# Reordering the interleaved decoder schedule: key projection and output projection split into steps, layer-norm, token-spread and down-expert steps moved

A Trainium2 kernel in raw Bass, reviewed for correctness before it was run.

## The reference

~~~python
import numpy as np
import jax
import jax.numpy as jnp
def _softmax(x, axis=-1):
    return jax.nn.softmax(x, axis=axis)
def _gelu(x):
    return jax.nn.gelu(x, approximate=True)
def _silu(x):
    return jax.nn.silu(x)
def _sigmoid(x):
    return jax.nn.sigmoid(x)
def _layernorm(x, axis=-1, eps=1e-05):
    m = jnp.mean(x, axis=axis, keepdims=True)
    v = jnp.var(x, axis=axis, keepdims=True)
    return (x - m) / jnp.sqrt(v + eps)
def _scatter_add(tgt, idx, src, axis=0):
    return tgt.at[idx].add(src)
def _segment_sum(src, seg, n):
    return jax.ops.segment_sum(src, seg, n)
kernel_name = 'mk_decoder_preln_d1_seqx_r4_61b5e3'
def setup_inputs(seed: int=0):
    np.random.seed(seed)
    _w = jnp.asarray
    def _rec_inputs():
        import jax
        import jax.numpy as jnp
        _rk = jax.random.key(seed)
        x = 7.22e-05 + 1 * jax.random.normal(jax.random.fold_in(_rk, 1), (16, 256, 256), jnp.float32)
        _lenS = 256 - jax.random.randint(jax.random.fold_in(_rk, 7), (16,), 0, max(1, 256 // 4) + 1, jnp.int32)
        _lenS2 = 256 - jax.random.randint(jax.random.fold_in(_rk, 8), (16,), 0, max(1, 256 // 4) + 1, jnp.int32)
        _ctx_1024P = jax.random.normal(jax.random.fold_in(_rk, 11), (16, 16, 256), jnp.float32)
        _ctx_1024c = jax.random.dirichlet(jax.random.fold_in(_rk, 511), 0.3 * jnp.ones((16,), jnp.float32), (16, 256))
        _ctx_1024t = jnp.einsum('bsk,bkd->bsd', _ctx_1024c, _ctx_1024P)
        _ctx_1024t = _ctx_1024t * jax.lax.rsqrt(jnp.mean(jnp.square(_ctx_1024t)) + 1e-12) * 0.953939
        ctx_1024 = 4.13588e-05 + 0.999923 * (_ctx_1024t + 0.3 * jax.random.normal(jax.random.fold_in(_rk, 611), (16, 256, 256), jnp.float32))
        return (x, ctx_1024)
    x, ctx_1024 = _rec_inputs()
    def _L0_attn_setup():
        import jax, jax.numpy as jnp
        import numpy as np
        B, S, D = (4, 1024, 256)
        key = jax.random.key(seed)
        ks = jax.random.split(key, 7)
        scale = 1.0 / np.sqrt(D)
        return {'x': jax.random.normal(ks[0], (B, S, D), dtype=jnp.float32), 'Wk': jax.random.normal(ks[1], (D, D), dtype=jnp.float32) * scale, 'bk': jax.random.normal(ks[2], (D,), dtype=jnp.float32) * scale, 'Wv': jax.random.normal(ks[3], (D, D), dtype=jnp.float32) * scale, 'bv': jax.random.normal(ks[4], (D,), dtype=jnp.float32) * scale, 'Wq': jax.random.normal(ks[5], (D, D), dtype=jnp.float32) * scale, 'bq': jax.random.normal(ks[6], (D,), dtype=jnp.float32) * scale}
    _L0_attn_all = _L0_attn_setup()
    _L0_attn_in = {k: v for k, v in _L0_attn_all.items() if k in ('Wk', 'bk', 'Wv', 'bv', 'Wq', 'bq')}
    del _L0_attn_all
    def _L0_xattn_setup():
        import jax, jax.numpy as jnp
        import numpy as np
        import math
        NUM_HEADS = 16
        KEY_DIM = 64
        MODEL_DIM = 256
        NEG_INF = -1000000000.0
        def _get_slopes(n):
            def pow2_slopes(n):
                start = 2 ** (-2 ** (-(math.log2(n) - 3)))
                return [start * start ** i for i in range(n)]
            if math.log2(n).is_integer():
                s = pow2_slopes(n)
            else:
                c = 2 ** math.floor(math.log2(n))
                s = pow2_slopes(c) + pow2_slopes(2 * c)[0::2][:n - c]
            return jnp.asarray(s, dtype=jnp.float32)
        key = jax.random.key(seed)
        ks = jax.random.split(key, 11)
        B, S, D = (4, 512, MODEL_DIM)
        P = NUM_HEADS * KEY_DIM
        sd = 1.0 / math.sqrt(D)
        return {'query': jax.random.normal(ks[0], (B, S, D), jnp.float32), 'key': jax.random.normal(ks[1], (B, S, D), jnp.float32), 'value': jax.random.normal(ks[2], (B, S, D), jnp.float32), 'Wq': jax.random.normal(ks[3], (D, P), jnp.float32) * sd, 'bq': jnp.zeros((P,), jnp.float32), 'Wk': jax.random.normal(ks[4], (D, P), jnp.float32) * sd, 'bk': jnp.zeros((P,), jnp.float32), 'Wv': jax.random.normal(ks[5], (D, P), jnp.float32) * sd, 'bv': jnp.zeros((P,), jnp.float32), 'Wo': jax.random.normal(ks[6], (P, D), jnp.float32) * (1.0 / math.sqrt(P)), 'bo': jnp.zeros((D,), jnp.float32)}
    _L0_xattn_all = _L0_xattn_setup()
    _L0_xattn_in = {k: v for k, v in _L0_xattn_all.items() if k in ('Wq', 'bq', 'Wk', 'bk', 'Wv', 'bv', 'Wo', 'bo')}
    del _L0_xattn_all
    def _L0_ffn_setup():
        import jax, jax.numpy as jnp
        import numpy as np
        D_MODEL = 256
        D1, D2 = (32, 32)
        F1, F2 = (64, 64)
        E = 64
        TOP_K = 2
        def kmoe(x_flat, W_router, A, B, scale, bias, d_in1, d_in2, d_out1, d_out2, top_k):
            logits = x_flat @ W_router.T
            vals, idx = jax.lax.top_k(logits, top_k)
            probs = jax.nn.softmax(vals, axis=-1)
            xs = x_flat.reshape(-1, d_in1, d_in2)
            Ag = A[idx]
            Bg = B[idx]
            Y = jnp.einsum('nkoi,nij,nkpj->nkop', Ag, xs, Bg)
            out = jnp.einsum('nkop,nk->nop', Y, probs).reshape(-1, d_out1 * d_out2)
            return out * scale + bias
        key = jax.random.key(seed)
        ks = jax.random.split(key, 12)
        s = 0.02
        return {'x': jax.random.normal(ks[0], (4, 512, D_MODEL), dtype=jnp.float32), 'W_up': jax.random.normal(ks[1], (E, D1 * D2), dtype=jnp.float32) * s, 'A_up': jax.random.normal(ks[2], (E, F1, D1), dtype=jnp.float32) * s, 'B_up': jax.random.normal(ks[3], (E, F2, D2), dtype=jnp.float32) * s, 'scale_up': jnp.ones((1,), dtype=jnp.float32), 'bias_up': jnp.zeros((F1 * F2,), dtype=jnp.float32), 'W_down': jax.random.normal(ks[4], (E, F1 * F2), dtype=jnp.float32) * s, 'A_down': jax.random.normal(ks[5], (E, D1, F1), dtype=jnp.float32) * s, 'B_down': jax.random.normal(ks[6], (E, D2, F2), dtype=jnp.float32) * s, 'scale_down': jnp.ones((1,), dtype=jnp.float32), 'bias_down': jnp.zeros((D1 * D2,), dtype=jnp.float32)}
    _L0_ffn_all = _L0_ffn_setup()
    _L0_ffn_in = {k: v for k, v in _L0_ffn_all.items() if k in ('W_up', 'A_up', 'B_up', 'scale_up', 'bias_up', 'W_down', 'A_down', 'B_down', 'scale_down', 'bias_down')}
    del _L0_ffn_all
    return {'x': x, 'ctx_1024': ctx_1024, 'L0_attn_Wk': _L0_attn_in['Wk'], 'L0_attn_bk': _L0_attn_in['bk'], 'L0_attn_Wv': _L0_attn_in['Wv'], 'L0_attn_bv': _L0_attn_in['bv'], 'L0_attn_Wq': _L0_attn_in['Wq'], 'L0_attn_bq': _L0_attn_in['bq'], 'L0_xattn_Wq': _L0_xattn_in['Wq'], 'L0_xattn_bq': _L0_xattn_in['bq'], 'L0_xattn_Wk': _L0_xattn_in['Wk'], 'L0_xattn_bk': _L0_xattn_in['bk'], 'L0_xattn_Wv': _L0_xattn_in['Wv'], 'L0_xattn_bv': _L0_xattn_in['bv'], 'L0_xattn_Wo': _L0_xattn_in['Wo'], 'L0_xattn_bo': _L0_xattn_in['bo'], 'L0_ffn_W_up': _L0_ffn_in['W_up'], 'L0_ffn_A_up': _L0_ffn_in['A_up'], 'L0_ffn_B_up': _L0_ffn_in['B_up'], 'L0_ffn_scale_up': _L0_ffn_in['scale_up'], 'L0_ffn_bias_up': _L0_ffn_in['bias_up'], 'L0_ffn_W_down': _L0_ffn_in['W_down'], 'L0_ffn_A_down': _L0_ffn_in['A_down'], 'L0_ffn_B_down': _L0_ffn_in['B_down'], 'L0_ffn_scale_down': _L0_ffn_in['scale_down'], 'L0_ffn_bias_down': _L0_ffn_in['bias_down']}
def reference(x, ctx_1024, L0_attn_Wk, L0_attn_bk, L0_attn_Wv, L0_attn_bv, L0_attn_Wq, L0_attn_bq, L0_xattn_Wq, L0_xattn_bq, L0_xattn_Wk, L0_xattn_bk, L0_xattn_Wv, L0_xattn_bv, L0_xattn_Wo, L0_xattn_bo, L0_ffn_W_up, L0_ffn_A_up, L0_ffn_B_up, L0_ffn_scale_up, L0_ffn_bias_up, L0_ffn_W_down, L0_ffn_A_down, L0_ffn_B_down, L0_ffn_scale_down, L0_ffn_bias_down):
    import jax
    import jax.numpy as jnp
    def _L0_attn_ref(x, Wk, bk, Wv, bv, Wq, bq):
        import jax, jax.numpy as jnp
        import numpy as np
        B, S, D = (4, 1024, 256)
        k = jnp.fft.fft(x @ Wk.T + bk)
        v = jnp.fft.fft(x @ Wv.T + bv)
        q = jnp.fft.fft(x @ Wq.T + bq)
        inv_q = jnp.conj(q)
        kv = jnp.cumsum(k * v, axis=1)
        queried = kv * inv_q
        nrm = jnp.sqrt(jnp.sum(jnp.abs(queried) ** 2, axis=-1, keepdims=True))
        queried = queried / (1e-09 + nrm)
        d = x.shape[-1]
        return jnp.real(jnp.fft.ifft(queried)) / np.sqrt(d).astype(np.float32)
    def _L0_xattn_ref(query, key, value, Wq, bq, Wk, bk, Wv, bv, Wo, bo):
        import jax, jax.numpy as jnp
        import numpy as np
        import math
        NUM_HEADS = 16
        KEY_DIM = 64
        MODEL_DIM = 256
        NEG_INF = -1000000000.0
        def _get_slopes(n):
            def pow2_slopes(n):
                start = 2 ** (-2 ** (-(math.log2(n) - 3)))
                return [start * start ** i for i in range(n)]
            if math.log2(n).is_integer():
                s = pow2_slopes(n)
            else:
                c = 2 ** math.floor(math.log2(n))
                s = pow2_slopes(c) + pow2_slopes(2 * c)[0::2][:n - c]
            return jnp.asarray(s, dtype=jnp.float32)
        B, S, _ = query.shape
        H, Kd = (NUM_HEADS, KEY_DIM)
        def split_heads(x):
            return x.reshape(B, S, H, Kd).transpose(0, 2, 1, 3)
        q = split_heads(query @ Wq + bq)
        k = split_heads(key @ Wk + bk)
        v = split_heads(value @ Wv + bv)
        logits = jnp.einsum('bhqd,bhkd->bhqk', q, k) / jnp.sqrt(jnp.float32(Kd))
        i = jnp.arange(S)[:, None]
        j = jnp.arange(S)[None, :]
        causal = jnp.where(i >= j, 0.0, NEG_INF).astype(jnp.float32)
        rel = (i - j).astype(jnp.float32)
        slopes = _get_slopes(H)
        alibi = slopes[:, None, None] * rel
        logits = logits + causal[None, None, :, :] + alibi[None, :, :, :]
        weights = jax.nn.softmax(logits, axis=-1)
        attn = jnp.einsum('bhqk,bhkd->bhqd', weights, v)
        concat = attn.transpose(0, 2, 1, 3).reshape(B, S, H * Kd)
        return concat @ Wo + bo
    def _L0_ffn_ref(x, W_up, A_up, B_up, scale_up, bias_up, W_down, A_down, B_down, scale_down, bias_down):
        import jax, jax.numpy as jnp
        import numpy as np
        D_MODEL = 256
        D1, D2 = (32, 32)
        F1, F2 = (64, 64)
        E = 64
        TOP_K = 2
        def kmoe(x_flat, W_router, A, B, scale, bias, d_in1, d_in2, d_out1, d_out2, top_k):
            logits = x_flat @ W_router.T
            vals, idx = jax.lax.top_k(logits, top_k)
            probs = jax.nn.softmax(vals, axis=-1)
            xs = x_flat.reshape(-1, d_in1, d_in2)
            Ag = A[idx]
            Bg = B[idx]
            Y = jnp.einsum('nkoi,nij,nkpj->nkop', Ag, xs, Bg)
            out = jnp.einsum('nkop,nk->nop', Y, probs).reshape(-1, d_out1 * d_out2)
            return out * scale + bias
        orig_shape = x.shape
        x_flat = x.reshape(-1, D1 * D2)
        h = kmoe(x_flat, W_up, A_up, B_up, scale_up, bias_up, D1, D2, F1, F2, TOP_K)
        h = jax.nn.gelu(h, approximate=False)
        y = kmoe(h, W_down, A_down, B_down, scale_down, bias_down, F1, F2, D1, D2, TOP_K)
        return y.reshape(*orig_shape[:-1], D_MODEL)
    x = x + _L0_attn_ref(_layernorm(x, axis=-1), L0_attn_Wk, L0_attn_bk, L0_attn_Wv, L0_attn_bv, L0_attn_Wq, L0_attn_bq)
    x = x + _L0_xattn_ref(_layernorm(x, axis=-1), ctx_1024, ctx_1024, L0_xattn_Wq, L0_xattn_bq, L0_xattn_Wk, L0_xattn_bk, L0_xattn_Wv, L0_xattn_bv, L0_xattn_Wo, L0_xattn_bo)
    x = x + _L0_ffn_ref(_layernorm(x, axis=-1), L0_ffn_W_up, L0_ffn_A_up, L0_ffn_B_up, L0_ffn_scale_up, L0_ffn_bias_up, L0_ffn_W_down, L0_ffn_A_down, L0_ffn_B_down, L0_ffn_scale_down, L0_ffn_bias_down)
    return x
_drawn_inputs = setup_inputs
def setup_inputs(seed=0):
    import zlib
    import numpy as np
    out = dict(_drawn_inputs(seed))
    spreads = {'L0_xattn_bq': (0.0, 0.321),
     'L0_xattn_bk': (0.0, 0.8),
     'L0_xattn_bv': (0.0, 0.1),
     'L0_xattn_bo': (0.0, 0.1),
     'L0_ffn_bias_up': (0.0, 0.8),
     'L0_ffn_bias_down': (0.0, 0.1)}
    factors = {'L0_attn_Wk': 8.0,
     'L0_attn_bk': 8.0,
     'L0_attn_Wv': 8.0,
     'L0_attn_bv': 8.0,
     'L0_attn_Wq': 8.0,
     'L0_attn_bq': 8.0,
     'L0_ffn_W_up': 8.0,
     'L0_ffn_A_up': 8.0,
     'L0_ffn_B_up': 8.0,
     'L0_ffn_W_down': 8.0,
     'L0_ffn_A_down': 8.0,
     'L0_ffn_B_down': 8.0}
    for name, (base, spread) in spreads.items():
        noise = np.random.default_rng([zlib.crc32(name.encode()), seed]).standard_normal(out[name].shape)
        drawn = base * np.exp(spread * noise) if base else spread * noise
        out[name] = jnp.asarray(drawn.astype(out[name].dtype))
    for name, factor in factors.items():
        out[name] = (out[name] * factor).astype(out[name].dtype)
    return out
~~~

## The kernel before

This version passed the check below.

Parts that the change does not touch are left out, as marked.

~~~python
import math
from contextlib import ExitStack
import numpy as np
import concourse.bass as bass
from concourse import mybir
F32 = mybir.dt.float32
I32 = mybir.dt.int32
U32 = mybir.dt.uint32
ALU = mybir.AluOpType
ACT = mybir.ActivationFunctionType
P = 128
BATCH, SEQ, DIM = 16, 256, 256
RT = SEQ // P
CT = DIM // P
HEADS, KEY = 16, 64
PAIRS = HEADS // 2
EXPERTS, TOPK = 64, 2
TOKENS = SEQ * DIM // 1024
D1, F1 = 32, 64
UP_TOK = P // D1
UP_GROUPS = TOKENS // UP_TOK
DN_TOK = 8
DN_GROUPS = TOKENS // DN_TOK
UP_SLOTS, DN_SLOTS = 4, 3
GROUPS = UP_GROUPS + DN_GROUPS
CHOOSERS = {"pool": {"up": range(0, 2), "dn": range(0, 0)},
            "dve": {"up": range(2, 5), "dn": range(0, 8)},
            "act": {"up": range(5, 8), "dn": range(8, 16)}}
LOADED = 4
CHOOSE_PARTS = 2
LN_EPS = 1e-5
BIG = 1.0e9
TOP = 3.0e38
# ... lines 34 to 43 left out
def decoder_layer(nc, t, out):
    ctx = ExitStack()
    with ctx:
        def sb(name, shape, dt=F32):
            return ctx.enter_context(nc.sbuf_tensor(name, shape, dt))
        def sem(name):
            return ctx.enter_context(nc.semaphore(name))
# ... lines 51 to 105 left out
        A_UP, B_UP = TOPK * UP_TOK * F1, TOPK * F1
        A_DN, B_DN = DN_TOK * TOPK * D1, DN_TOK // 2 * TOPK * D1
# ... lines 108 to 110 left out
        W = [sb(f"W{i}", [P, A_DN // 2]) for i in (0, 1)]
# ... lines 112 to 126 left out
        def bank(name):
            return ctx.enter_context(nc.psum_tensor(name, [P, 512], F32))
        TR, S0, S1, PT, O, FA, FB, G = (bank(n) for n in ("TR", "S0", "S1", "PT", "O", "FA", "FB", "G"))
        S, F, X = [S0, S1], [FA, FB], [O, TR]
# ... lines 131 to 164 left out
        FOURIER_LOADS = 6
        ATTN_LOADS = 10
        FFN_LOADS = 9
# ... lines 168 to 172 left out
        def share_of(name, layer):
            units = CHOOSERS[name][layer]
            return units, units.start * (UP_GROUPS if layer == "up" else DN_GROUPS)
        def fetch_offsets(held, kind, n, name):
            layer, g, step = ("up", n, 2 * F1) if n < UP_GROUPS else ("dn", n - UP_GROUPS, 2 * D1)
            if g % LOADED:
                return
# ... lines 180 to 184 left out
            for i, value in enumerate(values):
                later, unit = divmod(i, len(units))
                held[later, units[unit]] = value
        def choose_up(copy, held, g, units):
            to = chosen_up[g % UP_SLOTS]
            for unit in units:
                n, k = divmod(unit, TOPK)
                a, b = (k * UP_TOK + n) * F1, A_UP + k * F1
                dst = to[n * D1:(n + 1) * D1, a:a + F1]
# ... lines 194 to 197 left out
        def choose_dn(copy, held, g, units):
            to = chosen_dn[g % DN_SLOTS]
            for unit in units:
                n, k = divmod(unit, TOPK)
                u, half = n // 2, n % 2
                a, b = ((u * TOPK + k) * 2 + half) * D1, A_DN + (u * TOPK + k) * D1
                dst = to[half * F1:(half + 1) * F1, a:a + D1]
                dst = bass.AP(dst.tensor, dst.offset, [dst.ap[0], [b - a, 2], [1, D1]])
                src = experts_dn[:, bass.ds(held[g % LOADED, unit], 2 * D1)]
                last = copy(dst, src.rearrange("p (m c) -> p m c", m=2))
            return last
        def both_halves(run, eng):
            run(0, None)
            with eng.Fori(0, BATCH - 1) as c:
                run(c + 1, c)
            run(None, BATCH - 1)
        ORDER = [("ln3_stats", None), ("ln1_stats", None), ("ln3", None), ("k_proj", None), ("ln3_turn", None),
                 ("ln1", None), ("ln1_turn", None), ("logits_up", None), ("route_top_up", None), ("f_proj", None),
                 ("product_kv", None), ("route_up", None), ("choose", (0, 0)), ("cumulate", None), ("v_proj", 0),
                 ("choose", (1, 0)), ("product_q", None), ("v_proj", 1), ("choose", (2, 0))]
        beside_up = {0: [("v_proj", 2)], 1: [("v_proj", 3), ("Q", None)], 3: [("inverse", None)], 5: [("power", None)],
                     6: [("fpower", None)], 7: [("x1", None)], 8: [("ln2_stats", None)], 10: [("ln2", None)],
                     11: [("ln2_turn", None)], 14: [("q_proj", 0)], 16: [("q_proj", 1)]}
        for g in range(UP_GROUPS + 1):
            ORDER.append(("up", g))
            if g + 3 < UP_GROUPS:
                ORDER.append(("choose", (g + 3, 0)))
            ORDER += beside_up.get(g, [])
        ORDER += [("logits_dn", None), ("route_top_dn", None)]
        for i in range(HEADS + 5):
            ORDER.append(("head", i))
            if i == 0:
                ORDER += [("q_proj", 2), ("route_dn", None)]
            if i == 1:
                ORDER.append(("q_proj", 3))
            if i in (1, 3):
                ORDER.append(("choose", (UP_GROUPS, i // 2)))
            elif i >= 4 and (i - 4) // 2 < DN_GROUPS:
                g, second = divmod(i - 4, 2)
                if g + 1 < DN_GROUPS:
                    ORDER.append(("choose", (UP_GROUPS + g + 1, second)))
                ORDER.append(("dn_second" if second else "dn_first", g))
        ORDER += [("wo", None), ("final", None), ("wo_add", None)]
        FFN_STEPS = {"ln3_stats", "ln3", "ln3_turn", "x2_bias", "logits_up", "route_top_up", "route_up", "choose", "up",
                     "logits_dn", "route_top_dn", "route_dn", "dn_first", "dn_second", "final"}
        def go(steps, b, c):
            for name, n in ORDER:
                which = c if name in FFN_STEPS else b
                if which is None or name not in steps:
                    continue
                if n is None:
                    steps[name](which)
                else:
                    steps[name](which, n)
        @block.sync
        def _(sp):
            for dst, src in ((wnat[:, 0], t["Wk"]), (wnat[:, 1], t["Wv"]), (wnat[:, 2], t["Wq"]), (dft, t["dft"])):
                sp.dma_start(dst, src.rearrange("(j p) c -> p j c", p=P)).then_inc(fourier_tables, 16)
            sp.dma_start(bnat, t["b_fourier"]).then_inc(fourier_tables, 16)
            sp.dma_start(ident[:, :], t["ident"]).then_inc(fourier_tables, 16)
            def load(b):
                if not isinstance(b, int) or b > 0:
                    sp.wait_ge(x1_done, at(b, 2, 0))
                    sp.wait_ge(proj_done, at(b, 15, -4))
                sp.dma_start(x[:, :, :], t["x"][b].rearrange("(t p) c -> p t c", p=P)).then_inc(x_loaded, 16)
                sp.dma_start(ctxT[:, :, :], t["ctxT"][b].rearrange("(t p) s -> p t s", p=P)).then_inc(ctx_loaded, 16)
            def store(c):
                sp.wait_ge(out_ready, at(c, 1, 1))
# ... lines 266 to 271 left out
            sp.dma_start(bin_weight[:, :], t["bin_weight"]).then_inc(attn_tables, 16)
            for dst, name in ((wk, "xWk"), (wv, "xWv"), (wq, "xWq"), (wo, "xWo")):
                sp.dma_start(dst[:, :, :], t[name].rearrange("(j p) c -> p j c", p=P)).then_inc(attn_tables, 16)
            for dst, name in ((bq, "xbq"), (bk, "xbk"), (bv, "xbv")):
                sp.dma_start(dst[:, :], t[name]).then_inc(attn_tables, 16)
            sp.dma_start(bo_row, t["xbo"]).then_inc(attn_tables, 16)
# ... lines 278 to 292 left out
        def _(pool):
# ... lines 294 to 301 left out
            def deviation(b, k):
                hold(pool, passed, ln_moments[k], at(b, 2, 2))
                pool.tensor_scalar(var_eps[:, k, :], moments[:, k, :, 1], LN_EPS, None, ALU.add).then_inc(ln_rstd[k], 1)
                pool.wait_ge(ln_rstd[k], at(b, 2, 1))
                pool.tensor_tensor(rstd[:, k, :], var_eps[:, k, :], inv_root[:, :], ALU.pow).then_inc(ln_rstd[k], 1)
            def fpower_root(b):
                pool.wait_ge(fpower_kept, at(b, 1, 1))
                pool.tensor_tensor(fnorm[:, :], fpower[:, :], root[:, :], ALU.pow).then_inc(fnorm_step, 1)
                hold(pool, passed, fnorm_step, at(b, 2, 1))
                pool.tensor_scalar(fnorm[:, :], fnorm[:, :], 1e-9, None, ALU.add).then_inc(fnorm_step, 1)
            def cross(b, k, left, left_sem, left_n, right):
                pool.wait_ge(left_sem, left_n)
                pool.wait_ge(proj_kept, at(b, 26, 12 + 2 * k))
                pool.tensor_tensor(prodB[:, 0:256], left[:, 0:256], right[:, 256:512], ALU.mult).then_inc(crossed, 1)
                pool.tensor_tensor(prodB[:, 256:512], left[:, 256:512], right[:, 0:256], ALU.mult).then_inc(crossed, 1)
                pool.wait_ge(straight, at(b, 2, k + 1))
                hold(pool, passed, crossed, at(b, 4, 2 * k + 2))
                to, zero = (0, 256) if k == 0 else (256, 0)
                pool.tensor_copy(prodB[0:1, to:to + 256], prodA[0:1, 256:512]).then_inc(lane_fixed, 1)
                pool.memset(prodB[0:1, zero:zero + 256], 0.0).then_inc(lane_fixed, 1)
# ... lines 322 to 330 left out
            held = {}
            def choose(c, n_part):
                n = n_part[0]
                if n < UP_GROUPS:
                    fetch_offsets(held, mybir.EngineType.Pool, n, "pool")
                    if n >= UP_SLOTS:
                        hold(pool, passed, second_done, at(c, GROUPS, n - UP_SLOTS + 1))
                    choose_up(pool.tensor_copy, held, n, CHOOSERS["pool"]["up"]).then_inc(chosen_pool, 1)
            def route_up(c):
                hold(pool, passed, offsets_ready, at(c, 2, 1))
            steps = {"choose": choose, "route_up": route_up,
                     "ln1": lambda b: deviation(b, 0), "ln2": lambda b: deviation(b, 1), "ln3": lambda c: deviation(c, 2),
                     "product_kv": lambda b: cross(b, 0, kF, proj_kept, at(b, 26, 12), vF),
                     "product_q": lambda b: cross(b, 1, KV, summed, at(b, 2, 2), qF),
                     "fpower": fpower_root, "ln2_turn": bias_x1, "logits_up": bias_x2}
            both_halves(lambda b, c: go(steps, b, c), pool)
        @block.scalar
        def _(act):
            act.wait_ge(folded, 3)
            for i, s in enumerate((S0, S1, PT)):
                act.copy(wf[:, :, i, :], s[:, :].rearrange("p (j f) -> p j f", j=CT)).then_inc(folded_kept, 1)
            act.wait_ge(folded, 4)
            act.copy(bf[:, :, 0:3], TR[:, 0:8].rearrange("p (j i) -> p j i", j=2)[:, :, 0:3]).then_inc(folded_kept, 1)
            act.wait_ge(attn_tables, 16 * ATTN_LOADS)
            act.mul(bq_neg[:, :], bq[:, :], -1.0 / math.sqrt(KEY)).then_inc(folded_kept, 1)
            act.wait_ge(folded, 5)
            act.copy(out_bias[:, :], O[:, 0:DIM]).then_inc(bias_made, 1)
            act.wait_ge(folded_kept, 5)
            def k_proj(b):
                for r in range(4):
                    act.wait_ge(proj_done, at(b, 15, r + 1))
                    for i in range(2):
                        m = 2 * r + i
                        act.activation(kT[:, m, :], k_banks[r][:, i * 256:(i + 1) * 256], ACT.Identity,
                                       bias=bk[:, m:m + 1]).then_inc(proj_kept, 1)
            def keep_xnT(b, k):
                act.wait_ge(xn_turned, at(b, 2, k))
                act.copy(xnT[:, :, :], TR[:, :].rearrange("p (c s) -> p c s", c=CT)).then_inc(xnT_ready, 1)
            def f_proj(b):
                for i, (dst, s) in enumerate(((kF, S0), (vF, S1), (qF, PT))):
                    act.wait_ge(proj_done, at(b, 15, 5 + i))
                    for half in range(2):
                        act.activation(dst[:, half * 256:(half + 1) * 256], s[:, half * 256:(half + 1) * 256],
                                       ACT.Identity, bias=bf[:, half, i:i + 1]).then_inc(proj_kept, 1)
            def v_proj(b, r):
                if isinstance(b, int) and r == 0:
                    act.wait_ge(vals_ones, 2)
                act.wait_ge(proj_done, at(b, 15, 8 + r))
                act.copy(vals[:, r // 2, (r % 2) * 8:(r % 2) * 8 + 8, 0:KEY],
                         v_banks[r][:, :].rearrange("p (h d) -> p h d", d=KEY)).then_inc(proj_kept, 1)
            def inverse(b):
                act.wait_ge(Q_ready, at(b, 2, 2))
                act.activation(Qsq, Q, ACT.Square).then_inc(Qsq_ready, 1)
            def q_proj(b, r):
                act.wait_ge(proj_done, at(b, 15, 12 + r))
                for i in range(2):
                    m = 2 * r + i
                    act.activation(qT[:, m, :], q_banks[r][:, i * 256:(i + 1) * 256], ACT.Identity,
                                   bias=bq_neg[:, m:m + 1], scale=-1.0 / math.sqrt(KEY)).then_inc(proj_kept, 1)
            def head(b, i):
                e = i - 2
                if 0 <= e < HEADS and e % 2 == 0:
                    act.wait_ge(probs_turned, at(b, 16, e + 1))
                    act.copy(probsT[e % 2], PT[:, 0:384]).then_inc(probsT_act, 1)
                if i < HEADS:
                    act.wait_ge(scores_masked, at(b, 32, 2 * i + 2))
                    for rt, (lo, hi) in enumerate(((0, 128), (128, 384))):
                        act.activation(probs[i % 3][:, lo:hi], probs[i % 3][:, lo:hi], ACT.Exp,
                                       bias=neg_max[:, i % 3, rt:rt + 1], scale=-1.0).then_inc(probs_ready, 1)
                if i >= 5 and i % 2 == 1:
                    m = (i - 5) // 2
                    act.wait_ge(pair_turned, at(b, 8, m + 1))
                    act.copy(qT[:, m, :], X[m % 2][:, 0:256]).then_inc(pair_kept, 1)
            def ln3(c):
                act.wait_ge(xn3_turned, at(c, 1, 1))
                act.copy(xn3T[:, :, :], FA[:, :].rearrange("p (c s) -> p c s", c=CT)).then_inc(xn3T_ready, 1)
                act.wait_ge(xn3T_ready, at(c, 1, 1))
                act.wait_ge(zeroed, 1 + UP_SLOTS + DN_SLOTS)
                for n in (0, 1):
                    for il in range(4):
                        act.copy(*own_parts(n, il)).then_inc(own_act, 1)
            def route_exp(c, layer):
                act.wait_ge(gap_ready, at(c, 2, layer + 1))
                act.activation(egap[:, :], gap[:, :], ACT.Exp).then_inc(gap_exp, 1)
            def route(c, layer):
                hold(act, passed, offsets_ready, at(c, 2, layer + 1))
            held = {}
            def choose(c, n_part):
                n, part = n_part
                layer = "up" if n < UP_GROUPS else "dn"
                units = CHOOSERS["act"][layer]
                if part == 0:
                    fetch_offsets(held, mybir.EngineType.Activation, n, "act")
                if n < UP_GROUPS:
                    choose_up(act.copy, held, n, units).then_inc(chosen_act, 1)
                else:
                    g = n - UP_GROUPS
                    if g >= DN_SLOTS and part == 0:
                        hold(act, passed, second_done, at(c, GROUPS, n - DN_SLOTS + 1))
                    cut = len(units) // CHOOSE_PARTS
                    last = choose_dn(act.copy, held, g, units[:cut] if part == 0 else units[cut:])
                    if part == CHOOSE_PARTS - 1:
                        last.then_inc(chosen_act, 1)
            def up(c, g):
                if g == 0:
                    return
                g -= 1
                act.wait_ge(hidden_in, at(c, 16, g + 1))
                cols = slice(g * UP_TOK * F1, (g + 1) * UP_TOK * F1)
                act.activation(h[0:F1, cols], pre[g % 2], ACT.Gelu).then_inc(h_ready, 1)
                above = h[F1:P, cols].rearrange("p (u c) -> p u c", c=2 * F1)[:, :, 0:2 * F1 - F1 // 2]
                shifted = pre[g % 2].rearrange("p (u c) -> p u c", c=2 * F1)[:, :, F1 // 2:2 * F1]
                act.activation(above, shifted, ACT.Gelu).then_inc(h_ready, 1)
            steps = {"k_proj": k_proj, "ln1_turn": lambda b: keep_xnT(b, 1), "f_proj": f_proj, "v_proj": v_proj,
                     "inverse": inverse, "ln2_turn": lambda b: keep_xnT(b, 2), "q_proj": q_proj, "head": head,
                     "ln3_turn": ln3, "route_top_up": lambda c: route_exp(c, 0), "route_up": lambda c: route(c, 0),
                     "up": up, "route_top_dn": lambda c: route_exp(c, 1), "route_dn": lambda c: route(c, 1),
                     "choose": choose}
            both_halves(lambda b, c: go(steps, b, c), act)
        @block.tensor
        def _(pe):
            pe.wait_ge(fourier_tables, 16 * FOURIER_LOADS)
            for i, s in enumerate((S0, S1, PT)):
                for ct in range(CT):
                    for j in range(2):
                        mm = pe.matmul(s[:, ct * 256:(ct + 1) * 256], wnat[:, i, j, ct * P:(ct + 1) * P],
                                       dft[:, j, :], start=(j == 0), stop=(j == 1))
                mm.then_inc(folded, 1)
            for half in range(2):
                for j in range(2):
                    mm = pe.matmul(TR[:, 4 * half:4 * half + 3], dft[:, j, half * P:(half + 1) * P],
                                   bnat[:, j, :], start=(j == 0), stop=(j == 1))
            mm.then_inc(folded, 1)
            pe.wait_ge(attn_tables, 16 * ATTN_LOADS)
            pe.wait_ge(bv_spread, 1)
            pe.wait_ge(vals_ones, 2)
            for m in range(PAIRS):
                pe.matmul(O[:, 0:DIM], bv_wide[:, m, :], wo[:, m, :], start=(m == 0), stop=False)
            pe.matmul(O[:, 0:DIM], ones[0:1, :], bo_row, start=False, stop=True).then_inc(folded, 1)
            pe.wait_ge(folded_kept, 5)
            pe.wait_ge(bias_made, 1)
            def k_proj(b):
                pe.wait_ge(ctx_loaded, at(b, 16, 16))
                pe.wait_ge(scores_masked, at(b, 32, 0))
                pe.wait_ge(probsT_act, at(b, 8, 0))
                pe.wait_ge(probsT_dve, at(b, 8, 0))
                pe.wait_ge(x2_done, at(b, 1, 0))
                for r in range(4):
                    for i in range(2):
                        m = 2 * r + i
                        for ct in range(CT):
                            mm = pe.matmul(k_banks[r][:, i * 256:(i + 1) * 256], wk[:, ct, m * P:(m + 1) * P],
                                           ctxT[:, ct, :], start=(ct == 0), stop=(ct == CT - 1))
                    mm.then_inc(proj_done, 1)
            def turn(b, k):
                pe.wait_ge(ln_done[k - 1], at(b, 2, 2))
                if k == 1:
                    pe.wait_ge(pair_kept, at(b, 8, 0))
                else:
                    pe.wait_ge(x1_done, at(b, 2, 2))
                for ct in range(CT):
                    for rt in range(RT):
                        mm = pe.transpose(TR[:, ct * 256 + rt * P:ct * 256 + (rt + 1) * P],
                                          xn[:, rt, ct * P:(ct + 1) * P], ident[:, :])
                mm.then_inc(xn_turned, 1)
            def f_proj(b):
                pe.wait_ge(xnT_ready, at(b, 2, 1))
                for i, s in enumerate((S0, S1, PT)):
                    pe.wait_ge(proj_kept, at(b, 26, 2 * i + 2))
                    for half in range(2):
                        for ct in range(CT):
                            mm = pe.matmul(s[:, half * 256:(half + 1) * 256], wf[:, ct, i, half * P:(half + 1) * P],
                                           xnT[:, ct, :], start=(ct == 0), stop=(ct == CT - 1))
                    mm.then_inc(proj_done, 1)
            def v_proj(b, r):
                pe.wait_ge(proj_kept, at(b, 26, 10 + 2 * r if r < 3 else 8))
                for ct in range(CT):
                    mm = pe.matmul(v_banks[r][:, :], ctxT[:, ct, (r // 2) * P:(r // 2 + 1) * P],
                                   wv[:, ct, (r % 2) * 512:(r % 2 + 1) * 512], start=(ct == 0), stop=(ct == CT - 1))
                mm.then_inc(proj_done, 1)
            def inverse(b):
                pe.wait_ge(Q_ready, at(b, 2, 2))
                pe.wait_ge(proj_kept, at(b, 26, 18))
                for rt in range(RT):
                    for half in range(2):
# ... lines 516 to 524 left out
            def q_proj(b, r):
# ... lines 526 to 529 left out
                elif r == 0:
                    pe.wait_ge(proj_kept, at(b, 26, 17))
                for i in range(2):
                    m = 2 * r + i
                    for ct in range(CT):
                        mm = pe.matmul(q_banks[r][:, i * 256:(i + 1) * 256], wq[:, ct, m * P:(m + 1) * P],
                                       xnT[:, ct, :], start=(ct == 0), stop=(ct == CT - 1))
                mm.then_inc(proj_done, 1)
            def head(b, i):
                e = i - 3
                if 0 <= e < HEADS:
                    if e % 2 == 0:
                        pe.wait_ge(probsT_act, at(b, 8, e // 2 + 1))
                    else:
                        pe.wait_ge(probsT_dve, at(b, 8, e // 2 + 1))
                e = i - 2
                if 0 <= e < HEADS:
                    pe.wait_ge(probs_ready, at(b, 32, 2 * e + 2))
                    for j in range(3):
                        mm = pe.transpose(PT[:, j * P:(j + 1) * P], probs[e % 3][:, j * P:(j + 1) * P], ident[:, :])
                    mm.then_inc(probs_turned, 1)
                if i < HEADS:
                    m, lo = i // 2, (i % 2) * KEY
                    if i % 4 == 0:
                        pe.wait_ge(proj_kept, at(b, 26, 20 + i // 2))
                    pe.matmul(S[i % 2][:, 0:P], qT[lo:lo + KEY, m, 0:P], kT[lo:lo + KEY, m, 0:P], start=True, stop=True)
                    pe.matmul(S[i % 2][:, P:3 * P], qT[lo:lo + KEY, m, P:2 * P], kT[lo:lo + KEY, m, :],
                              start=True, stop=True).then_inc(scores_done, 1)
                e = i - 3
                if 0 <= e < HEADS:
                    m = e // 2
                    if e % 2 == 0 and m >= 2:
                        pe.wait_ge(pair_kept, at(b, 8, m - 1))
                    to, o = X[m % 2], (e % 2) * RT * (KEY + 1)
                    p = probsT[e % 2]
                    pe.matmul(to[:, o:o + KEY + 1], p[:, 0:P], vals[:, 0, e, :], start=True, stop=True)
                    o += KEY + 1
                    pe.matmul(to[:, o:o + KEY + 1], p[:, P:2 * P], vals[:, 0, e, :], start=True, stop=False)
                    pe.matmul(to[:, o:o + KEY + 1], p[:, 2 * P:3 * P], vals[:, 1, e, :], start=False, stop=True)\
                      .then_inc(pv_done, 1)
                if i >= 5 and i % 2 == 1:
                    turn_pair(b, (i - 5) // 2)
            def turn_pair(b, m):
                pe.wait_ge(pair_normed, at(b, 8, m + 1))
                for rt in range(RT):
                    mm = pe.transpose(X[m % 2][:, rt * P:(rt + 1) * P], pair[m % 2][:, rt, :], ident[:, :])
                mm.then_inc(pair_turned, 1)
            def wo_proj(b):
                pe.wait_ge(pair_kept, at(b, 8, PAIRS - 1))
                for rt in range(RT):
                    for m in range(PAIRS):
                        if rt == 0 and m == PAIRS - 1:
                            pe.wait_ge(pair_kept, at(b, 8, PAIRS))
                        mm = pe.matmul(O[:, rt * 256:(rt + 1) * 256], qT[:, m, rt * P:(rt + 1) * P], wo[:, m, :],
                                       start=(m == 0), stop=(m == PAIRS - 1))
                mm.then_inc(wo_done, 1)
            def ln3(c):
                pe.wait_ge(ln_done[2], at(c, 2, 2))
                for ct in range(CT):
                    for rt in range(RT):
                        mm = pe.transpose(FA[:, ct * 256 + rt * P:ct * 256 + (rt + 1) * P],
                                          xn3[:, rt, ct * P:(ct + 1) * P], ident[:, :])
                mm.then_inc(xn3_turned, 1)
            def logits_up(c):
                pe.wait_ge(xn3T_ready, at(c, 1, 1))
                pe.wait_ge(ffn_tables, 16 * FFN_LOADS)
                for r in range(UP_TOK):
                    for ct in range(CT):
                        n = r * CT + ct
                        rows = xn3T[:, ct, :].rearrange("p (n r) -> p r n", r=UP_TOK)[:, r, :]
                        mm = pe.matmul(G[0:F1, 0:EXPERTS], rows, r_up[:, n, :], start=(n == 0), stop=(n == 2 * UP_TOK - 1))
                mm.then_inc(logits_done, 1)
            def logits_dn(c):
# ... lines 603 to 606 left out
                mm.then_inc(logits_done, 1)
            def route(c, layer):
                pe.wait_ge(route_ready, at(c, 4, 2 * layer + 2))
                pe.matmul(G[:, 128:384], ones[0:F1, :], route_diag[:, :], start=True, stop=True).then_inc(route_spread, 1)
            def up(c, g):
                if g < UP_GROUPS:
                    pe.wait_ge(chosen_act, at(c, GROUPS, g + 1))
                    pe.wait_ge(chosen_dve, at(c, GROUPS, g + 1))
                    pe.wait_ge(chosen_pool, at(c, UP_GROUPS, g + 1))
                    if g == 0:
                        pe.wait_ge(own_act, at(c, 8, 8))
# ... lines 618 to 620 left out
                if g >= 1:
# ... lines 622 to 631 left out
                    mm.then_inc(second_done, 1)
            def dn_first(c, g):
                pe.wait_ge(chosen_act, at(c, GROUPS, UP_GROUPS + g + 1))
                hold(pe, passed, chosen_dve, at(c, GROUPS, UP_GROUPS + g + 1))
                w = TOPK * D1
# ... lines 637 to 642 left out
                mm.then_inc(first_done, 1)
            def dn_second(c, g):
                pe.wait_ge(W_ready, at(c, GROUPS, UP_GROUPS + g + 1))
                if g >= 2:
                    pe.wait_ge(y_kept, at(c, 32, 4 * g - 4))
# ... lines 648 to 655 left out
                mm.then_inc(second_done, 1)
            def final(c):
                pe.wait_ge(y_kept, at(c, 32, 32))
                for rt in range(RT):
# ... lines 660 to 670 left out
        def _(dve):
# ... lines 672 to 679 left out
            def layernorm(b, k, src, dst):
                dve.wait_ge(ln_rstd[k], at(b, 2, 2))
                for rt in range(RT):
                    dve.tensor_scalar(dst[:, rt, :], src[:, rt, :], moments[:, k, rt, 0:1], rstd[:, k, rt:rt + 1],
                                      ALU.subtract, ALU.mult).then_inc(ln_done[k], 1)
            def ln1_stats(b):
                dve.wait_ge(x_loaded, at(b, 16, 16))
                ln_moments_of(b, 0, x)
            def product_kv(b):
                dve.wait_ge(proj_kept, at(b, 26, 12))
                dve.tensor_tensor(prodA, kF, vF, ALU.mult).then_inc(straight, 1)
            def cumulate(b):
# ... lines 692 to 696 left out
            def product_q(b):
                dve.wait_ge(summed, at(b, 2, 2))
                dve.wait_ge(proj_kept, at(b, 26, 14))
                dve.tensor_tensor(prodA, KV, qF, ALU.mult).then_inc(straight, 1)
            def spectrum(b):
# ... lines 702 to 717 left out
            def head(b, i):
                e = i - 2
                if 0 <= e < HEADS and e % 2 == 1:
                    dve.wait_ge(probs_turned, at(b, 16, e + 1))
                    dve.tensor_copy(probsT[e % 2], PT[:, 0:384]).then_inc(probsT_dve, 1)
                if i < HEADS:
                    hold(dve, passed, scores_done, at(b, 16, i + 1))
                    if i == 0:
                        dve.wait_ge(ffn_tables, 16 * FFN_LOADS)
                    for rt, (lo, hi) in enumerate(((0, 128), (128, 384))):
                        dve.tensor_tensor_reduce(probs[i % 3][:, lo:hi], S[i % 2][:, lo:hi],
                                                 neg_bias[:, i, (1 - rt) * P:2 * P], 1.0, TOP, ALU.add, ALU.min,
                                                 neg_max[:, i % 3, rt:rt + 1]).then_inc(scores_masked, 1)
                e = i - 3
                if 0 <= e < HEADS and e % 2 == 1:
                    m = e // 2
                    dve.wait_ge(pv_done, at(b, 16, e + 1))
                    att = X[m % 2][:, 0:2 * RT * (KEY + 1)].rearrange("p (h t d) -> p h t d", h=2, t=RT)
                    dve.reciprocal(rsum[:, m % 2, :, :], att[:, :, :, KEY]).then_inc(rsum_ready, 1)
                    dve.wait_ge(rsum_ready, at(b, 8, m + 1))
                    dve.tensor_tensor(pair[m % 2].rearrange("p t (h d) -> p h t d", h=2), att[:, :, :, 0:KEY],
                                      spread(rsum[:, m % 2, :, :], 3, KEY), ALU.mult).then_inc(pair_normed, 1)
            def wo_add(b):
                dve.wait_ge(wo_done, at(b, 1, 1))
                dve.wait_ge(x1_biased, at(b, 1, 1))
                dve.wait_ge(out_ready, at(b, 1, 0))
                dve.tensor_tensor(x2[:, :, :], O[:, :].rearrange("p (t c) -> p t c", t=RT), x1[:, :, :], ALU.add)\
                   .then_inc(x2_done, 1)
            def ln3_stats(c):
                dve.wait_ge(x2_done, at(c, 1, 1))
                ln_moments_of(c, 2, x2)
            def ln3(c):
                dve.wait_ge(result_free, at(c, 1, 1))
                layernorm(c, 2, x2, xn3)
            def spread_tokens(c):
                dve.wait_ge(xn3T_ready, at(c, 1, 1))
                dve.wait_ge(zeroed, 1 + UP_SLOTS + DN_SLOTS)
                for n in (2, 3):
                    for il in range(4):
                        dve.tensor_copy(*own_parts(n, il)).then_inc(own_dve, 1)
            def route_top(c, layer):
                step = 2 * F1 if layer == 0 else 2 * D1
                hold(dve, passed, logits_done, at(c, 2, layer + 1))
                dve.max(top_val[:, :], G[0:F1, 0:EXPERTS]).then_inc(top_found, 1)
# ... lines 762 to 764 left out
                dve.wait_ge(top_found, at(c, 4, 2 * layer + 2))
                dve.tensor_scalar(place[:, :], top_idx[:, 0:TOPK], float(step), None, ALU.mult).then_inc(route_step, 1)
                dve.wait_ge(gap_exp, at(c, 2, layer + 1))
                dve.tensor_scalar(den[:, :], egap[:, :], 1.0, None, ALU.add).then_inc(route_step, 1)
                dve.wait_ge(route_step, at(c, 8, 4 * layer + 2))
                dve.reciprocal(prob[:, 0:1], den[:, :]).then_inc(route_step, 1)
# ... lines 771 to 778 left out
            def route_keep(c, layer):
# ... lines 780 to 791 left out
                for j in range(n):
                    rows = slice(j * width, (j + 1) * width)
                    dve.tensor_copy(pm[rows, 0:groups * TOPK].rearrange("p (g k) -> p g k", k=TOPK),
                                    G[rows, 128:256].rearrange("p (g n k) -> p n g k", n=n, k=TOPK)[:, j])\
                       .then_inc(pm_ready, 1)
            def route(c, layer):
                route_keep(c, layer)
                hold(dve, passed, offsets_ready, at(c, 2, layer + 1))
            held = {}
            def choose(c, n_part):
                n, part = n_part
                layer = "up" if n < UP_GROUPS else "dn"
# ... lines 804 to 814 left out
            def weigh(c, n, width, per_group):
# ... lines 816 to 818 left out
                if g == 0:
                    dve.wait_ge(pm_ready, at(c, 6, 4 if up_layer else 6))
                cols = per_group * width
                dve.tensor_tensor(W[g % 2][:, 0:cols].rearrange("p (s w) -> p s w", w=width),
# ... lines 823 to 838 left out
            def keep_y(c, g):
                dve.wait_ge(second_done, at(c, GROUPS, UP_GROUPS + g + 1))
                rows = DN_TOK * 4
                y = G[g % 2 * F1:g % 2 * F1 + D1, 0:DN_TOK * D1].rearrange("p (s c i) -> p i c s", c=CT, i=4)
                for il in range(4):
                    dve.tensor_copy(yT[il * D1:(il + 1) * D1, :, g * rows:(g + 1) * rows], y[:, il]).then_inc(y_kept, 1)
            def final(c):
                dve.wait_ge(x2_biased, at(c, 1, 1))
                dve.wait_ge(y_turned, at(c, 1, 1))
# ... lines 848 to 878 left out
def kernel(**inputs):
# ... lines 880 to 882 left out
    E = EXPERTS
    def columns(v):
        return v.reshape(-1, P).T
    arrays = {
# ... lines 887 to 897 left out
        "bias_up": np.tile(a["L0_ffn_bias_up"].reshape(F1, F1).T, (2, 1)),
        "bias_dn": np.tile(a["L0_ffn_bias_down"].reshape(4, DIM), (P // 4, 1)),
# ... lines 900 to 904 left out
    t = {k: nc.dram_tensor(f"in_{k}", v.shape, mybir.dt.from_np(v.dtype), kind="ExternalInput").ap() for k, v in arrays.items()}
    out = nc.dram_tensor("out", (BATCH, SEQ, DIM), F32, kind="ExternalOutput").ap()
# ... lines 907 to 910 left out
~~~

## The change

The kernel runs the attention of batch b beside the FFN of batch b-1, with TensorE, VectorE, ScalarE and GpSimd following one global list of steps. The change splits the key projection into four steps and the output projection into two, so that TensorE can start three banks before the previous residual add has finished. It moves the first layer norm and its transpose ahead of work that does not need them, and has ScalarE spread its token blocks later. The down-projection groups start one head later, with expert selection further ahead, and the last second-stage product sits between the two halves of the output projection.

~~~diff
--- before.py
+++ after.py
@@ -210,10 +210,11 @@
             run(0, None)
             with eng.Fori(0, BATCH - 1) as c:
                 run(c + 1, c)
             run(None, BATCH - 1)
-        ORDER = [("ln3_stats", None), ("ln1_stats", None), ("ln3", None), ("k_proj", None), ("ln3_turn", None),
-                 ("ln1", None), ("ln1_turn", None), ("logits_up", None), ("route_top_up", None), ("f_proj", None),
+        ORDER = [("ln3_stats", None), ("ln1_stats", None), ("ln3", None), ("ln1", None),
+                 ("k_proj", 0), ("k_proj", 1), ("k_proj", 2), ("ln3_turn", None), ("ln1_turn", None), ("k_proj", 3),
+                 ("logits_up", None), ("route_top_up", None), ("f_proj", None),
                  ("product_kv", None), ("route_up", None), ("choose", (0, 0)), ("cumulate", None), ("v_proj", 0),
                  ("choose", (1, 0)), ("product_q", None), ("v_proj", 1), ("choose", (2, 0))]
         beside_up = {0: [("v_proj", 2)], 1: [("v_proj", 3), ("Q", None)], 3: [("inverse", None)], 5: [("power", None)],
                      6: [("fpower", None)], 7: [("x1", None)], 8: [("ln2_stats", None)], 10: [("ln2", None)],
@@ -223,22 +224,19 @@
             if g + 3 < UP_GROUPS:
                 ORDER.append(("choose", (g + 3, 0)))
             ORDER += beside_up.get(g, [])
         ORDER += [("logits_dn", None), ("route_top_dn", None)]
-        for i in range(HEADS + 5):
+        for i in range(HEADS + 4):
             ORDER.append(("head", i))
             if i == 0:
                 ORDER += [("q_proj", 2), ("route_dn", None)]
             if i == 1:
                 ORDER.append(("q_proj", 3))
-            if i in (1, 3):
-                ORDER.append(("choose", (UP_GROUPS, i // 2)))
-            elif i >= 4 and (i - 4) // 2 < DN_GROUPS:
-                g, second = divmod(i - 4, 2)
-                if g + 1 < DN_GROUPS:
-                    ORDER.append(("choose", (UP_GROUPS + g + 1, second)))
-                ORDER.append(("dn_second" if second else "dn_first", g))
-        ORDER += [("wo", None), ("final", None), ("wo_add", None)]
+            if 2 <= i < 2 + 2 * DN_GROUPS:
+                ORDER.append(("choose", (UP_GROUPS + (i - 2) // 2, i % 2)))
+            if i >= 5:
+                ORDER.append(("dn_second" if i % 2 == 0 else "dn_first", (i - 5) // 2))
+        ORDER += [("wo", 0), ("dn_second", DN_GROUPS - 1), ("wo", 1), ("final", None), ("wo_add", None)]
         FFN_STEPS = {"ln3_stats", "ln3", "ln3_turn", "x2_bias", "logits_up", "route_top_up", "route_up", "choose", "up",
                      "logits_dn", "route_top_dn", "route_dn", "dn_first", "dn_second", "final"}
         def go(steps, b, c):
             for name, n in ORDER:
@@ -355,15 +353,14 @@
             act.mul(bq_neg[:, :], bq[:, :], -1.0 / math.sqrt(KEY)).then_inc(folded_kept, 1)
             act.wait_ge(folded, 5)
             act.copy(out_bias[:, :], O[:, 0:DIM]).then_inc(bias_made, 1)
             act.wait_ge(folded_kept, 5)
-            def k_proj(b):
-                for r in range(4):
-                    act.wait_ge(proj_done, at(b, 15, r + 1))
-                    for i in range(2):
-                        m = 2 * r + i
-                        act.activation(kT[:, m, :], k_banks[r][:, i * 256:(i + 1) * 256], ACT.Identity,
-                                       bias=bk[:, m:m + 1]).then_inc(proj_kept, 1)
+            def k_proj(b, r):
+                act.wait_ge(proj_done, at(b, 15, r + 1))
+                for i in range(2):
+                    m = 2 * r + i
+                    act.activation(kT[:, m, :], k_banks[r][:, i * 256:(i + 1) * 256], ACT.Identity,
+                                   bias=bk[:, m:m + 1]).then_inc(proj_kept, 1)
             def keep_xnT(b, k):
                 act.wait_ge(xn_turned, at(b, 2, k))
                 act.copy(xnT[:, :, :], TR[:, :].rearrange("p (c s) -> p c s", c=CT)).then_inc(xnT_ready, 1)
             def f_proj(b):
@@ -403,8 +400,9 @@
                     act.copy(qT[:, m, :], X[m % 2][:, 0:256]).then_inc(pair_kept, 1)
             def ln3(c):
                 act.wait_ge(xn3_turned, at(c, 1, 1))
                 act.copy(xn3T[:, :, :], FA[:, :].rearrange("p (c s) -> p c s", c=CT)).then_inc(xn3T_ready, 1)
+            def spread_tokens(c):
                 act.wait_ge(xn3T_ready, at(c, 1, 1))
                 act.wait_ge(zeroed, 1 + UP_SLOTS + DN_SLOTS)
                 for n in (0, 1):
                     for il in range(4):
@@ -442,9 +440,9 @@
                 shifted = pre[g % 2].rearrange("p (u c) -> p u c", c=2 * F1)[:, :, F1 // 2:2 * F1]
                 act.activation(above, shifted, ACT.Gelu).then_inc(h_ready, 1)
             steps = {"k_proj": k_proj, "ln1_turn": lambda b: keep_xnT(b, 1), "f_proj": f_proj, "v_proj": v_proj,
                      "inverse": inverse, "ln2_turn": lambda b: keep_xnT(b, 2), "q_proj": q_proj, "head": head,
-                     "ln3_turn": ln3, "route_top_up": lambda c: route_exp(c, 0), "route_up": lambda c: route(c, 0),
+                     "ln3_turn": ln3, "logits_up": spread_tokens, "route_top_up": lambda c: route_exp(c, 0), "route_up": lambda c: route(c, 0),
                      "up": up, "route_top_dn": lambda c: route_exp(c, 1), "route_dn": lambda c: route(c, 1),
                      "choose": choose}
             both_halves(lambda b, c: go(steps, b, c), act)
         @block.tensor
@@ -468,21 +466,22 @@
                 pe.matmul(O[:, 0:DIM], bv_wide[:, m, :], wo[:, m, :], start=(m == 0), stop=False)
             pe.matmul(O[:, 0:DIM], ones[0:1, :], bo_row, start=False, stop=True).then_inc(folded, 1)
             pe.wait_ge(folded_kept, 5)
             pe.wait_ge(bias_made, 1)
-            def k_proj(b):
-                pe.wait_ge(ctx_loaded, at(b, 16, 16))
-                pe.wait_ge(scores_masked, at(b, 32, 0))
-                pe.wait_ge(probsT_act, at(b, 8, 0))
-                pe.wait_ge(probsT_dve, at(b, 8, 0))
-                pe.wait_ge(x2_done, at(b, 1, 0))
-                for r in range(4):
-                    for i in range(2):
-                        m = 2 * r + i
-                        for ct in range(CT):
-                            mm = pe.matmul(k_banks[r][:, i * 256:(i + 1) * 256], wk[:, ct, m * P:(m + 1) * P],
-                                           ctxT[:, ct, :], start=(ct == 0), stop=(ct == CT - 1))
-                    mm.then_inc(proj_done, 1)
+            def k_proj(b, r):
+                if r == 0:
+                    pe.wait_ge(ctx_loaded, at(b, 16, 16))
+                    pe.wait_ge(scores_masked, at(b, 32, 0))
+                    pe.wait_ge(probsT_act, at(b, 8, 0))
+                    pe.wait_ge(probsT_dve, at(b, 8, 0))
+                if r == 3:
+                    pe.wait_ge(x2_done, at(b, 1, 0))
+                for i in range(2):
+                    m = 2 * r + i
+                    for ct in range(CT):
+                        mm = pe.matmul(k_banks[r][:, i * 256:(i + 1) * 256], wk[:, ct, m * P:(m + 1) * P],
+                                       ctxT[:, ct, :], start=(ct == 0), stop=(ct == CT - 1))
+                mm.then_inc(proj_done, 1)
             def turn(b, k):
                 pe.wait_ge(ln_done[k - 1], at(b, 2, 2))
                 if k == 1:
                     pe.wait_ge(pair_kept, at(b, 8, 0))
@@ -573,16 +572,14 @@
                 pe.wait_ge(pair_normed, at(b, 8, m + 1))
                 for rt in range(RT):
                     mm = pe.transpose(X[m % 2][:, rt * P:(rt + 1) * P], pair[m % 2][:, rt, :], ident[:, :])
                 mm.then_inc(pair_turned, 1)
-            def wo_proj(b):
-                pe.wait_ge(pair_kept, at(b, 8, PAIRS - 1))
-                for rt in range(RT):
-                    for m in range(PAIRS):
-                        if rt == 0 and m == PAIRS - 1:
-                            pe.wait_ge(pair_kept, at(b, 8, PAIRS))
-                        mm = pe.matmul(O[:, rt * 256:(rt + 1) * 256], qT[:, m, rt * P:(rt + 1) * P], wo[:, m, :],
-                                       start=(m == 0), stop=(m == PAIRS - 1))
+            def wo_proj(b, rt):
+                for m in range(PAIRS):
+                    if rt == 0 and m in (0, PAIRS - 1):
+                        pe.wait_ge(pair_kept, at(b, 8, PAIRS - 1 if m == 0 else PAIRS))
+                    mm = pe.matmul(O[:, rt * 256:(rt + 1) * 256], qT[:, m, rt * P:(rt + 1) * P], wo[:, m, :],
+                                   start=(m == 0), stop=(m == PAIRS - 1))
                 mm.then_inc(wo_done, 1)
             def ln3(c):
                 pe.wait_ge(ln_done[2], at(c, 2, 2))
                 for ct in range(CT):
@@ -737,9 +734,9 @@
                     dve.wait_ge(rsum_ready, at(b, 8, m + 1))
                     dve.tensor_tensor(pair[m % 2].rearrange("p t (h d) -> p h t d", h=2), att[:, :, :, 0:KEY],
                                       spread(rsum[:, m % 2, :, :], 3, KEY), ALU.mult).then_inc(pair_normed, 1)
             def wo_add(b):
-                dve.wait_ge(wo_done, at(b, 1, 1))
+                dve.wait_ge(wo_done, at(b, 2, 2))
                 dve.wait_ge(x1_biased, at(b, 1, 1))
                 dve.wait_ge(out_ready, at(b, 1, 0))
                 dve.tensor_tensor(x2[:, :, :], O[:, :].rearrange("p (t c) -> p t c", t=RT), x1[:, :, :], ALU.add)\
                    .then_inc(x2_done, 1)
~~~

## The check

The check is the build for the chip, then a run in the instruction-level simulator with its race detector on. The run must end, and the outputs must be finite and agree with the reference within bounds. The ways it can end:

A. it passes
B. a data race: two accesses to the same memory (SBUF, PSUM or DRAM) that nothing orders, a PSUM bank conflict among them
C. a semaphore race: a wait that different increments can meet, or an increment or clear that is not ordered with a wait and can change what the wait sees
D. deadlock or hang: instructions wait on each other for ever, whether the build finds the cycle, the simulator stops, or the run times out
E. NaN or inf turns up in an output or on the way
F. wrong values: finite, but they differ from the reference by more than the check allows
G. a read of memory that was never written or still holds another tile's data, or an access out of bounds
H. the build refuses the kernel: no space, an operand or instruction that the hardware rules do not allow, or a check of the builder such as low-precision accumulation
I. the chip stops the program with an error

## The review, before the run

**Narrowed wait on the key projection (highest risk).** `pe.wait_ge(x2_done, at(b, 1, 0))` now guards only `r == 3`.
- `f_proj` waits for `2 * i + 2` before S0, S1 and PT, so `k_banks[0..2]` are those three banks. `v_proj` r=3 waits for `proj_kept` 8 and `wo_add` reads O, so `k_banks[3]` is O.
- S0 and S1 were last read by the masking (`scores_masked`, 32 per batch). PT was last read by the two copies (`probsT_act` and `probsT_dve`, 8 each). All three waits remain at `r == 0`, and O keeps `x2_done`.
- The old wait also ordered PE behind VectorE's `final`. If the hidden PE `final` turned y into S0, S1 or PT, the next trip's k0..k2 would race with that read. The other FFN steps shown use FA, FB and G, and the old wait list names each attention bank's reader, so this looks unlikely.

**TR and FA.** `turn(b, 1)` and PE `ln3` now run before the `x2_done` wait. They wait for `ln_done[0]` and `ln_done[2]`. VectorE produces those after `ln3_stats` has waited for `x2_done`, so both are still behind `wo_add`. TR's last copy is covered by `pair_kept`, `at(b, 8, 0)`.

**Counts for the projections.** PE and ACT both visit k0, k1, k2, k3, then f, v, q. `proj_done` stays 4+3+4+4 = 15 and `proj_kept` stays 8+6+4+8 = 26. The ctxT reload at `at(b, 15, -4)` still means 11 done, the last reader being v. `xnT_ready` now precedes k3, but `f_proj` needs `proj_kept` of only 2, 4 and 6.

**Output projection.** `wo_done` rises twice per batch and `wo_add` waits for `at(b, 2, 2)`. At rt=0, m=0 PE waits for `pair_kept` 7, which covers pair 6, the last user of O. At m=7 it waits for 8. The rt=1 group uses other columns and starts after rt=0 is complete. Its start flag clears written-bits but not data, as the Trainium skill's "PSUM — Partial Sum Buffer" says. The product between them writes G.

**Head loop, 20 trips instead of 21.** The last pair is turned and kept at i=19, and i=20 did no head work.
- `choose` covers i=2..17: groups 16..23, parts 0 and 1 in order.
- `dn_first(g)` is at i=5+2g, so 0..7. `dn_second(g)` is at i=6+2g, so 0..6, and group 7 follows `("wo", 0)`. All 8 occur once.

**Three slots of `chosen_dn`.** Selection of g is at i=2+2g and `dn_second(g-3)` is at i=2g, so the slot is free and the wait for `second_done` looks only backwards. On VectorE `keep_y(g-3)` precedes that selection too. `chosen_act` for g rises at i=3+2g, before `dn_first(g)`.

**W, F and G.** PE still alternates first and second, so reuse of W and F two groups later follows `W_ready` and `second_done`. The `y_kept` wait of 4g-4 is unchanged, and alternate groups of G lie in different quadrants.

**Deadlock.** Each checked wait points to an earlier step, or to another engine's half of the same step without a cycle. ACT's k3 needs only PE's k3, which needs the old `x2_done`. VectorE's `ln1` needs Pool's `ln1`, whose order after Pool's `ln3` is unchanged.

**ln1 moved earlier and `spread_tokens` moved later.** PE's reads of `xn` for the previous batch end before VectorE's head work. A hidden alias of `xn` with `xn3` would break this, but nothing shown suggests one. `own_act` still rises 8 times before PE `up(0)`.

**Indices, dtypes, numerics.** `go` tests `n is None`, so n=0 is passed on. Shapes, arithmetic and accumulation order are unchanged.

Least trusted: the lost `x2_done` ordering before k0..k2, together with the unseen bank of PE `final`.

A 86%, B 6%, C 1%, D 3%, E 0.5%, F 1.5%, G 0.5%, H 1%, I 0.5%

Forecast: A.

## The result

The version passed the check.

## Why

The run passed, so the race detector reported nothing unordered in what the run exercised, and nothing hung. No run with a part left out is shown, so the reasons below come from the code.

**Early k banks.** PE k0..k2 no longer wait for `x2_done`.
- `f_proj` waits for `proj_kept` 2, 4 and 6 before it writes S0, S1 and PT, which identifies the first three `k_banks`.
- Their last attention readers are the masking and the two probability copies. `scores_masked` (32 per batch), `probsT_act` and `probsT_dve` (8 each) are still waited for at `r == 0`.
- The fourth bank is not TR. The passing earlier version transposed into TR right after `k_proj` without waiting for `proj_kept` 8, which in the first trip, where no FFN step runs, would have raced with ScalarE's copy of k3.
- O fits: `wo_add` reads it, and `pe.wait_ge(x2_done, at(b, 1, 0))` stays at `r == 3`.

In the new order that wait is also implied for b ≥ 1. `ln3_turn` and `ln1_turn` come before k3 on PE. They wait for `ln_done` values that VectorE raises only after `dve.wait_ge(x2_done, at(c, 1, 1))`. If k_banks[3] is O, k3 placed with the first three and without the wait would have let PE overwrite O while `wo_add` read it (not run).

**Transposes moved ahead of k3.** ScalarE and PE both take k0, k1, k2, the two turns, then k3. `keep_xnT` waits for a transpose that PE issues before k3, so there is no cycle. If ScalarE had kept k3 before the turns while PE had it after, ScalarE would have waited for `proj_done` 4. PE would still have reached k3, since, in the lines shown, the turns need no ScalarE result of the same trip. That slip would cost time rather than hang (not run).

**Output projection.** `wo_done` now rises twice per batch, and `wo_add` waits for `at(b, 2, 2)`. With the old `at(b, 1, 1)` the wait for b=0 would be 1, so VectorE could read columns 256 to 511 of O while the second group wrote them (not run). The waits for `pair_kept` 7 and 8 sit in the rt=0 half and cover both halves, because PE is in order. Pair 6, the last user of O, is covered by the 7. The `dn_second` between the halves feeds `y_kept`, not O.

**Down-projection schedule.** DN_GROUPS is 64 / 8 = 8.
- `choose` for group g starts at i = 2 + 2g. `dn_first(g)` is at 5 + 2g for g = 0..7.
- `dn_second(g)` is at 6 + 2g for g = 0..6, and group 7 follows `("wo", 0)`.
- Slot reuse needs `dn_second(g - 3)`, which is at i = 2g, two steps before the selection. The earlier version had it at 2g - 1.
- `y_kept` therefore still reaches 32 before `final`. A missing group 7 would have left PE waiting there (not run).

**Loop length.** The last `turn_pair` is at i = 19. The old trip i = 20 did nothing in any branch shown.

**Not settled.** The bank that PE's `final` writes is in lines left out. The pass means that k0..k2 do not race with VectorE's `final`, but the line that ensures it is not visible. Parts of VectorE's `choose` are also unseen. Whether the new order is faster is not shown.

## On a chip

The pass does not show the speed on silicon or whether the new overlap pays off; nothing shown measures either. The margin to the bounds on a chip is also open.

## The review in hindsight

The forecast was right. The deciding step was to list the readers of each bank behind the dropped wait and to match them to the waits kept at `r == 0`, followed by the recount of `wo_done` as two per batch against `at(b, 2, 2)`.

One step was thinner than it looks: "`v_proj` r=3 waits for `proj_kept` 8 and `wo_add` reads O, so `k_banks[3]` is O." Those two facts do not exclude TR, which the reordering now writes between k2 and k3. The earlier passing order excludes it, because `turn(b, 1)` followed `k_proj` there with no wait on `proj_kept` 8.

The review noted that both turns are still behind `wo_add`, but did not draw the consequence that k3, which follows them on PE, is then behind `x2_done` for b ≥ 1 as well. That takes most of the weight off the kept wait at `r == 3`. The suspicion about PE `final` was fairly marked as open, since those lines are left out.

## What to carry to other kernels

When a wait is moved from the head of a step to one part of it, list every access the old wait ordered, including accesses of unrelated steps on the same engine, and for each one that conflicts with a part no longer behind the wait find what else orders it. When a step is split, recount its semaphore per trip and, if the count changed, change the waiter's multiplier and, where it waits for the last part of the trip, its offset too, as `at(b, 1, 1)` became `at(b, 2, 2)` here. When a shared step list is reordered, write the trip index of each producer and each slot reuse as a formula in g, and check the first and the last group separately.
